# A change to a kernel

A Trainium2 kernel in raw Bass. Each change is traced through the code before it is run; then its result is given, and at the end why.

## The inputs

The reference program's inputs, by name, type and shape:

~~~text
L0_attn_x: float32 [16, 512, 128]
L0_attn_gate_w: float32 [8, 128]
L0_attn_q_w: float32 [128, 128]
L0_attn_k_w: float32 [8, 128, 128]
L0_attn_v_w: float32 [8, 128, 128]
L0_attn_fmq1_w: float32 [16, 16]
L0_attn_fmq2_w: float32 [16, 16]
L0_attn_fmk1_w: float32 [16, 16]
L0_attn_fmk2_w: float32 [16, 16]
L0_attn_norm_w: float32 [16]
L0_attn_o_w: float32 [128, 128]
L0_ffn_lin0_w: float32 [128, 128]
L0_ffn_lin0_b: float32 [128]
L0_ffn_swi1_w1: float32 [128, 128]
L0_ffn_swi1_b1: float32 [128]
L0_ffn_swi1_w2: float32 [128, 128]
L0_ffn_swi1_b2: float32 [128]
L0_ffn_gate_w: float32 [8, 128]
L0_ffn_exp_w1: float32 [8, 128, 128]
L0_ffn_exp_w3: float32 [8, 128, 128]
L0_ffn_exp_w2: float32 [8, 128, 128]
L0_ffn_sh_w1: float32 [128, 256]
L0_ffn_sh_w3: float32 [128, 256]
L0_ffn_sh_w2: float32 [256, 128]
L0_ffn_lin1_w: float32 [128, 128]
L0_ffn_lin1_b: float32 [128]
L0_ffn_swi2_w1: float32 [128, 128]
L0_ffn_swi2_b1: float32 [128]
L0_ffn_swi2_w2: float32 [128, 128]
L0_ffn_swi2_b2: float32 [128]
L0_c: float32 [16, 128]
L0_wmod: float32 [128, 768]
~~~

## The kernel

This version passes the check below. Parts that the changes do not touch are left out, as marked.

~~~python
from contextlib import ExitStack
import concourse.bass as bass
from concourse import mybir
ALU = mybir.AluOpType
ACT = mybir.ActivationFunctionType
AX = mybir.AxisListType
F32 = mybir.dt.float32
F32R = mybir.dt.float32r
BF16 = mybir.dt.bfloat16
U32 = mybir.dt.uint32
I32 = mybir.dt.int32
P = 128
D = 128
NB = 16
S = 512
NT = S // P
TILES = NB * NT
E = 8
TOPA = 2
TOPF = 4
CAP = 256
H = 8
DK = 16
C = 64
NCH = CAP // C
ROW = 2 * D
G = NB * E
SH = 2
EPS = 1e-5
FAR = 1.0e6
LOW = -1.0e30
ZW = 1024
def bcast(ap, shape):
    return ap.to_broadcast(shape) if hasattr(ap, "to_broadcast") else ap.broadcast_to(shape)
def past(eng, semaphore, value):
    if not isinstance(value, int) or value > 0:
        eng.wait_ge(semaphore, value)
def adaln_block(nc, x, gate_wT, q_w, k_w, v_wT, fmT, norm_c, o_wT, lin0, lin0_b, s1w1, s1b1, s1w2, s1b2, fgateT,
                ew1, ew3, ew2, shw1, shw3, shw2, lin1, lin1_b, s2w1, s2b1, s2w2, s2b2, cT, wmod, out):
    ctx = ExitStack()
    with ctx:
        def sb(name, shape, dt=F32):
            return ctx.enter_context(nc.sbuf_tensor(name, shape, dt))
        def sem(name):
            return ctx.enter_context(nc.semaphore(name))
        hs = nc.dram_tensor("routed_rows", [G * CAP, ROW], F32, kind="Internal").ap()
        halves = hs.rearrange("r (k d) -> (r k) d", k=2)
        bank = [ctx.enter_context(nc.psum_tensor(f"bank{i}", [P, 512], F32)) for i in range(8)]
        PASSES = ((0, 0), (1, 0), (0, 1))
        x_all = sb("x_all", [P, TILES, D])
        hq = sb("hq", [P, TILES, ROW])
        ident = sb("ident", [P, P])
        identb = sb("identb", [P, P], BF16)
        headm = sb("headm", [P, P])
        parity = sb("parity", [P, 2])
        causal = sb("causal", [P, C])
        tri = sb("tri", [P, P], BF16)
        ones = sb("ones", [P, P], BF16)
        sel24 = sb("sel24", [3 * E, E, P], BF16)
        eslot = sb("eslot", [P, E])
        erow = sb("erow", [P, NB, E])
        mods = sb("mods", [P, 6, NB])
        gF = sb("gF", [P, E])
        mat = sb("mat", [P, 6, P])
        bias = sb("bias", [P, 6])
        w1s = sb("w1s", [P, E + SH, P])
# ... lines 67 to 80 stand in the diff
        gA = pb("gA", [P, E])
        ph = ExitStack()
        zero = ph.enter_context(nc.sbuf_tensor("zero", [P, 1, ZW], F32))
# ... lines 84 to 89 stand in the diff
        q_raw = ph.enter_context(nc.sbuf_tensor("q_raw", [P, P], F32))
        fm = ph.enter_context(nc.sbuf_tensor("fm", [P, 4, P], F32))
        cT_s = ph.enter_context(nc.sbuf_tensor("cT_s", [P, NB], F32))
        wmod_s = ph.enter_context(nc.sbuf_tensor("wmod_s", [P, 6 * P], F32))
        normc = ph.enter_context(nc.sbuf_tensor("normc", [P, 1], F32))
        sgn = ph.enter_context(nc.sbuf_tensor("sgn", [P, NB], F32))
        xh = ph.enter_context(nc.sbuf_tensor("xh", [P, 2, NT, D], F32))
        hT = ph.enter_context(nc.sbuf_tensor("hT", [P, 2, S], F32))
        q1s = ph.enter_context(nc.sbuf_tensor("q1s", [P, 2, S], F32))
        qT = ph.enter_context(nc.sbuf_tensor("qT", [P, 2, S], F32))
        tw = [ph.enter_context(nc.sbuf_tensor(f"tw{i}", [P, TILES, E], F32)) for i in range(4)]
        ta = [ph.enter_context(nc.sbuf_tensor(f"ta{i}", [P, TILES], F32)) for i in range(3)]
        selp = ph.enter_context(nc.sbuf_tensor("selp", [P, TILES, E], F32))
        selb = ph.enter_context(nc.sbuf_tensor("selb", [P, TILES, E], BF16))
        MASKS = 18
        NW0, NW1 = 7, 1 + 6 + 6 + 8
        EARLY = 2
        s_x = [sem(f"x_loaded{i}") for i in range(4)]
        s_w0 = sem("routing_weights_loaded")
        s_w1 = sem("other_weights_loaded")
        s_mask = sem("masks_made")
        s_zero = sem("zero_made")
        s_z = [sem("first_rows_zeroed"), sem("other_rows_zeroed")]
        s_silu = sem("c_silu")
        s_mod = sem("mod_product")
        s_fold = sem("kq_folded")
        s_wcopy = sem("folded_copied")
        s_bd = sem("features_masked")
        s_ch = sem("vector_chain")
        s_var = sem("variance_ready")
        s_sq = sem("deviation_ready")
        s_mods = sem("mods_ready")
        s_xh = sem("normalised")
        s_xT = sem("normalised_turned")
        s_hT = sem("modulated")
        s_qp = sem("q_products")
        s_q1 = sem("q1_copied")
        s_qf = sem("q_features")
        s_lgp = sem("logit_products")
        s_hb = sem("h_turned")
        s_hqh = sem("h_rows_kept")
        s_lg = sem("logits_kept")
        s_qb = sem("q_turned")
        s_hqq = sem("q_rows_kept")
        s_e0 = sem("exponent_in")
        s_e1 = sem("exponent_out")
        s_selb = sem("selection_ready")
        s_cnt = sem("counts_ready")
        def newton(dve, link, dev, var, y, t):
            link(dve.reciprocal(y, dev))
            link(dve.tensor_tensor(t, y, y, ALU.mult))
            link(dve.tensor_tensor(t, t, var, ALU.mult))
            link(dve.tensor_scalar(t, t, -0.5, 1.5, ALU.mult, ALU.add))
            link(dve.tensor_tensor(y, y, t, ALU.mult))
        def norm_stats(dve, link, var, t):
            link(dve.tensor_tensor(mean[:, :], stats[:, :, 1], stats[:, :, 4], ALU.add))
            link(dve.tensor_scalar(mean[:, :], mean[:, :], 0.5, None, ALU.mult))
            link(dve.tensor_tensor(t, stats[:, :, 1], stats[:, :, 4], ALU.subtract))
            link(dve.tensor_tensor(t, t, t, ALU.mult))
            link(dve.tensor_scalar(t, t, 0.25, EPS, ALU.mult, ALU.add))
# ... lines 150 to 161 stand in the diff
                xv = x.rearrange("b (i p) d -> p (b i) d", p=P)
                q = TILES // 4
                for n in range(4):
                    sp.dma_start(x_all[:, n * q:(n + 1) * q, :], xv[:, n * q:(n + 1) * q, :]).then_inc(s_x[n], 16)
                    if n == 0:
                        for dst, src in ((cT_s[:, :], cT), (wmod_s[:, :], wmod), (q_raw[:, :], q_w),
                                         (fm[:, :, :], fmT.rearrange("f k c -> k f c")), (gA[:, :], gate_wT),
                                         (normc[:, :], norm_c), (kw_raw[:, :, :], k_w.rearrange("e k c -> k e c"))):
                            sp.dma_start(dst, src).then_inc(s_w0, 16)
                zr = CAP * E * ROW // (P * ZW)
                def zero_rows(b):
                    sp.dma_start(hs[b * CAP * E:(b + 1) * CAP * E, :].rearrange("(p r) w -> p (r w)", p=P)
                                 .rearrange("p (r w) -> p r w", w=ZW),
                                 zero[:, :, :].to_broadcast([P, zr, ZW])).then_inc(s_z[b >= EARLY], 16)
                sp.wait_ge(s_zero, 1)
                for b in range(EARLY):
                    zero_rows(b)
                for n, src in enumerate((lin0, s1w1, s1w2, lin1, s2w1, s2w2)):
                    sp.dma_start(mat[:, n, :], src).then_inc(s_w1, 16)
                for n, src in enumerate((lin0_b, s1b1, s1b2, lin1_b, s2b1, s2b2)):
                    sp.dma_start(bias[:, n:n + 1], src).then_inc(s_w1, 16)
                for dst, src in ((oT[:, :], o_wT), (gF[:, :], fgateT), (vT[:, :, :], v_wT.rearrange("e c k -> c e k")),
                                 (w1s[:, 0:E, :], ew1.rearrange("e d h -> d e h")),
                                 (w3s[:, 0:E, :], ew3.rearrange("e d h -> d e h")),
                                 (w2s[:, 0:E, :], ew2.rearrange("e h d -> h e d")),
                                 (w1s[:, E:E + SH, :], shw1.rearrange("d (s h) -> d s h", s=SH)),
                                 (w3s[:, E:E + SH, :], shw3.rearrange("d (s h) -> d s h", s=SH)),
                                 (w2s[:, E:E + SH, :], shw2.rearrange("(s h) d -> h s d", s=SH))):
                    sp.dma_start(dst, src).then_inc(s_w1, 16)
                for b in range(EARLY, NB):
                    zero_rows(b)
                sp.wait_ge(s_z[0], 16 * EARLY)
                sp.wait_ge(s_z[1], 16 * (NB - EARLY))
            def steps(eng, step):
                for i in range(2):
                    step(i, i, i)
                with eng.Fori(1, NB // 2 - 1) as ii:
                    for u in range(2):
                        step(2 * ii + u, u, 2)
                for i in range(NB - 2, NB + 1):
                    step(i, i % 2, i)
            @block.gpsimd
            def _(pool):
                made = [0]
                def link(ins):
                    made[0] += 1
                    ins.then_inc(s_mask, 1)
                    pool.wait_ge(s_mask, made[0])
                pool.memset(zero[:, :, :], 0.0).then_inc(s_zero, 1)
                link(pool.memset(ident[:, :], 0.0))
                link(pool.affine_select(out=ident[:, :], in_=ident[:, :], compare_op=ALU.not_equal, fill=1.0, base=0,
                                        pattern=[[-1, P]], channel_multiplier=1))
                link(pool.tensor_copy(identb[:, :], ident[:, :]))
                link(pool.memset(headm[:, :], 1.0))
                hv = headm[:, :].rearrange("p (h d) -> p h d", d=DK)
                link(pool.affine_select(out=hv, in_=hv, compare_op=ALU.is_ge, fill=0.0, base=0,
                                        pattern=[[-DK, H], [0, DK]], channel_multiplier=1))
                link(pool.affine_select(out=hv, in_=hv, compare_op=ALU.is_ge, fill=0.0, base=DK - 1,
                                        pattern=[[DK, H], [0, DK]], channel_multiplier=-1))
                link(pool.memset(causal[:, :], 1.0))
                link(pool.affine_select(out=causal[:, :], in_=causal[:, :], compare_op=ALU.is_ge, fill=0.0, base=C,
                                        pattern=[[1, C]], channel_multiplier=-1))
                link(pool.affine_select(out=causal[0:C, :], in_=causal[0:C, :], compare_op=ALU.is_ge, fill=0.0,
                                        base=0, pattern=[[1, C]], channel_multiplier=-1))
                link(pool.memset(tri[:, :], 1.0))
                link(pool.affine_select(out=tri[:, :], in_=tri[:, :], compare_op=ALU.is_ge, fill=0.0, base=0,
                                        pattern=[[-1, P]], channel_multiplier=1))
                link(pool.memset(ones[:, :], 1.0))
# ... lines 230 to 233 left out
                link(pool.iota(eslot[:, :], [[-1, E]], base=E, channel_multiplier=0,
# ... lines 235 to 245 left out
            def _(act):
# ... lines 247 to 249 left out
                act.activation(q1T[:, :], bank[6][:, 0:P], ACT.Copy).then_inc(s_wcopy, 1)
                act.activation(q2T[:, :], bank[6][:, P:2 * P], ACT.Copy).then_inc(s_wcopy, 1)
# ... lines 252 to 279 left out
            def _(pe):
# ... lines 281 to 298 left out
                def step(i, u, at):
# ... lines 300 to 316 left out
                    if at < NB:
                        pe.wait_ge(s_hT, i + 1)
                        past(pe, s_qf, i - 1)
                        pe.matmul(bank[2 + 2 * u][:, :], q1T[:, :], hT[:, u, :], start=True, stop=True)
                        pe.matmul(bank[3 + 2 * u][:, :], q2T[:, :], hT[:, u, :], start=True,
# ... lines 322 to 336 left out
            def _(dve):
                count = [0]
                def link(ins):
                    count[0] += 1
                    ins.then_inc(s_ch, 1)
                    dve.wait_ge(s_ch, count[0])
                def stats_of(n):
                    q = TILES // 4
# ... lines 345 to 352 left out
                for f in range(4):
                    ins = dve.tensor_tensor(fm[:, f, :], fm[:, f, :], headm[:, :], ALU.mult)
                ins.then_inc(s_bd, 1)
# ... lines 356 to 358 left out
                for j in (1, 4):
                    link(dve.tensor_scalar(mods[:, j, :], mods[:, j, :], 1.0, None, ALU.add))
                for j in (2, 5):
                    link(dve.tensor_scalar(sgn[:, :], mods[:, j, :], 0.0, 2.0, ALU.is_ge, ALU.mult))
                    link(dve.tensor_scalar(sgn[:, :], sgn[:, :], -1.0, None, ALU.add))
# ... lines 364 to 374 left out
                def normalise(b, u):
                    past(dve, s_xT, b - 1)
                    for k in range(NT):
                        t = b * NT + k
                        ins = dve.tensor_scalar(xh[:, u, k, :], x_all[:, t, :], mean[:, bass.ds(t, 1)],
                                                rstd[:, bass.ds(t, 1)], ALU.subtract, ALU.mult)
                    ins.then_inc(s_xh, 1)
                def step(i, u, at):
                    if at < NB - 1:
                        normalise(i + 1, 1 - u)
                    if at:
                        dve.wait_ge(s_lgp, i)
                        dve.tensor_copy(lg[:, bass.ds((i - 1) * NT, NT), :],
# ... lines 388 to 395 left out
                for par in range(2):
                    link(dve.tensor_reduce(parity[:, par:par + 1],
                                           headm[:, :].rearrange("p (h r) -> p h r", r=2 * DK)[:, :, par * DK],
                                           AX.X, ALU.add))
# ... lines 400 to 402 left out
                one, two, left, t = (v[:, :, :] for v in (tw[0], tw[1], tw[3], tw[2]))
                m = ta[0][:, :]
                pick(dve, link, lg[:, :, :], one, t, m)
                link(dve.scalar_tensor_tensor(out=left, in0=one, scalar=LOW, in1=lg[:, :, :], op0=ALU.mult, op1=ALU.add))
                pick(dve, link, left, two, t, m)
                link(dve.tensor_reduce(m, lg[:, :, :], AX.X, ALU.max))
                link(dve.tensor_tensor(t, lg[:, :, :], m.unsqueeze(2).to_broadcast([P, TILES, E]), ALU.subtract))
                dve.sem_inc(s_e0, 1)
                link(dve.tensor_tensor(left, one, two, ALU.add))
                link(dve.tensor_copy(selb[:, :, :], left))
                dve.sem_inc(s_selb, 1)
                dve.wait_ge(s_e1, 1)
                link(dve.tensor_tensor(t, t, left, ALU.mult))
                link(dve.tensor_reduce(m, t, AX.X, ALU.add))
                link(dve.reciprocal(ta[1][:, :], m))
                link(dve.tensor_tensor(t, t, ta[1][:, :].unsqueeze(2).to_broadcast([P, TILES, E]), ALU.mult))
                dve.wait_ge(s_cnt, 1)
                cnt = lg[:, :, :]
                cb = lg[:, :, :].rearrange("p (b i) e -> p b i e", i=NT)
                tot = left.rearrange("p (b i) e -> p b i e", i=NT)
                link(dve.tensor_copy(cnt, bank[0][:, :].rearrange("p (t e) -> p t e", e=E)))
                link(dve.tensor_copy(left, bank[1][:, :].rearrange("p (t e) -> p t e", e=E)))
                for i in range(NT - 2, -1, -1):
                    link(dve.tensor_tensor(cb[:, :, i, :], cb[:, :, i, :], tot[:, :, i + 1, :], ALU.add))
                    if i:
                        link(dve.tensor_tensor(tot[:, :, i, :], tot[:, :, i, :], tot[:, :, i + 1, :], ALU.add))
                keep = left
# ... lines 430 to 432 left out
                for s, oh in enumerate((one, two)):
                    link(dve.tensor_tensor(oh, oh, keep, ALU.mult))
                    kept, row = ta[1][:, :], ta[2][:, :]
                    link(dve.tensor_reduce(kept, oh, AX.X, ALU.add))
                    prod = selp[:, :, :]
                    link(dve.tensor_tensor(prod, oh, t, ALU.mult))
                    link(dve.tensor_reduce(wslot[:, :, s], prod, AX.X, ALU.add))
                    link(dve.tensor_tensor(prod, oh, cnt, ALU.mult))
                    link(dve.tensor_reduce(row, prod, AX.X, ALU.add))
                    link(dve.tensor_scalar(idxg[:, :, s], row, 2.0, None, ALU.mult))
                    link(dve.tensor_scalar(kept, kept, -FAR, FAR, ALU.mult, ALU.add))
                    link(dve.tensor_tensor(row, row, kept, ALU.add))
                    link(dve.tensor_copy(idxs[:, :, s], row))
        ph.close()
        ph = ExitStack()
        def tb(name, shape, dt=F32):
            return ph.enter_context(nc.sbuf_tensor(name, shape, dt))
        RING = 4
# ... lines 451 to 453 left out
        rows = tb("rows", [P, RING, 2, ROW])
        hparts = tb("hparts", [P, 2, 2, 2 * P], F32R)
        turned = tb("turned", [P, RING, 2, 2 * P])
        k1s = tb("k1s", [P, 2 * P])
        kx = tb("kx", [P, NCH, 2, C])
        kr = tb("kr", [P, NCH - 1, P])
        vx = tb("vx", [P, 2, NCH, 4, 2, DK])
        att = tb("att", [P, NCH, 4, C])
        qx = tb("qx", [P, 2, NCH, 4, C])
        oTs = tb("oTs", [P, 2 * P])
        st = tb("st", [P, 3, P])
        ob = tb("ob", [P, 2, 2, P])
        s_scat = sem("rows_scattered")
        s_ld = [sem(f"rows_loaded{i}") for i in range(RING)]
        s_t = sem("rows_turned")
        s_te = sem("turned_copied")
        s_tl = sem("turned_low_part")
        s_qa = sem("q_split_upper")
        s_qd = sem("q_split_lower")
        s_k = sem("k_products")
        s_ke = sem("k1_copied")
        s_kf = sem("k_features")
        s_kt = sem("k_turned")
        s_kte = sem("k_rows_copied")
        s_v = sem("values_ready")
        s_ve = sem("values_copied")
        s_vz = sem("zeros_between")
        s_s = sem("scores_ready")
        s_a = sem("scores_masked")
        s_st = sem("states_ready")
        s_stm = sem("states_masked")
        s_ste = sem("states_summed")
        s_o = sem("attended")
        s_oc = sem("attended_copied")
        s_ot = sem("attended_turned")
        s_oe = sem("attended_rows_ready")
        s_os = [sem("attended_stored0"), sem("attended_stored1")]
        gst = tb("gst", [P, NT * TOPA, D])
        gidx = tb("gidx", [P, NT * TOPA], U32)
        NV = NT * H + NT
        var = tb("var", [P, NV])
        inv = tb("inv", [P, NV])
        tmp = tb("tmp", [P, NV])
        jt = tb("jt", [P, S])
        jh = tb("jh", [P, S])
        jm = tb("jm", [P, S])
        js = tb("js", [P, S])
        h2 = tb("h2", [P, S])
        bst = tb("bst", [P, NT, 6])
        mv = tb("mv", [P, NT, 2])
        s_g = sem("rows_gathered")
        s_cc = sem("combine_chain")
        s_on = sem("heads_normalised")
        s_onT = sem("heads_turned")
        s_onc = sem("heads_copied")
        s_y = sem("projected")
        s_yc = sem("gated")
        s_yT = sem("gated_turned")
        s_x2 = sem("residual_added")
        s_ne = sem("norm_variance")
        s_nc = sem("deviation_chain")
        s_fx = sem("ff_normalised")
        s_fT = sem("ff_turned")
        s_fh = sem("ff_modulated")
        s_l0 = sem("ff_linear")
        s_l0c = sem("ff_linear_copied")
        s_w1 = sem("ff_gate_product")
        s_sg = sem("ff_gate")
        s_w2 = sem("ff_up_product")
        s_h2 = sem("ff_hidden")
# ... lines 524 to 529 stand in the diff
            for b in range(LAG):
                batch(b, b)
            with eng.Fori(LAG, NB - 2) as b:
# ... lines 533 to 538 stand in the diff
            @block.gpsimd
            def _(pool):
                def scatter_tile(rows_of, places):
                    pool.indirect_dma_start(hs, bass.IndirectOffsetOnAxis(places, 0), rows_of, None,
                                            bounds_check=G * CAP - 1, oob_is_err=False).then_inc(s_scat, 16)
                def scatter_early(b):
                    past(pool, s_scat, 16 * NT * TOPA * b)
                    for i in range(NT):
                        for s in range(TOPA):
                            t = b * NT + i
                            scatter_tile(hq[:, t, :], idxs[:, t, s:s + 1])
                def scatter(b):
                    pool.wait_ge(s_scat, 16 * NT * TOPA * b)
                    pool.tensor_copy(srow[:, :, :], hq[:, bass.ds(b * NT, NT), :])
                    pool.tensor_copy(sidx[:, :], idxs[:, bass.ds(b * NT, NT), :]
                                     .rearrange("p i s -> p (i s)"))
                    pool.drain()
                    for i in range(NT):
                        for s in range(TOPA):
                            k = i * TOPA + s
                            scatter_tile(srow[:, i, :], sidx[:, k:k + 1])
                def gather(b):
                    for i in range(2):
                        pool.wait_ge(s_os[i], 16 * (E // 2) * (b + 1))
                    past(pool, s_onT, b)
                    pool.tensor_copy(gidx[:, :], idxg[:, bass.ds(b * NT, NT), :].rearrange("p i s -> p (i s)"))
                    pool.drain()
                    for k in range(NT * TOPA):
                        pool.indirect_dma_start(gst[:, k, :], None, halves,
                                                bass.IndirectOffsetOnAxis(gidx[:, k:k + 1], 0),
                                                bounds_check=2 * G * CAP - 1, oob_is_err=False).then_inc(s_g, 16)
                def batch(b, at):
                    if there(at - 1):
                        gather(b - 1)
                    if there(at + EARLY):
                        scatter(b + EARLY)
                    if there(at - 3):
                        pool.wait_ge(s_h2, b - 2)
                        pool.tensor_copy(h_all[:, bass.ds((b - 3) * NT, NT), :],
                                         h2[:, :].rearrange("p (i d) -> p i d", d=D)).then_inc(s_hk, 1)
                for b in range(EARLY):
                    scatter_early(b)
                rounds(pool, batch, NB + LAG)
                pool.wait_ge(s_scat, 16 * NT * TOPA * NB)
            @block.sync
            def _(sp):
                hv = hs.rearrange("(g a p) w -> g p a w", a=2, p=P)
                ov = hs[:, 0:D].rearrange("(g a p) d -> g p a d", a=2, p=P)
                def load(g, slot):
                    sp.dma_start(rows[:, slot, :, :], hv[g]).then_inc(s_ld[slot], 16)
                def batch(b, at):
                    last = at == NB - 1
                    for e in range(E):
                        g = b * E + e
                        if not last or e < E - AHEAD - RING:
                            sp.wait_ge(s_t, g + AHEAD + 1)
                            if e == E - AHEAD - RING:
                                sp.wait_ge(s_scat, 16 * NT * TOPA * (b + 2))
                            load(g + AHEAD + RING, (e + AHEAD) % RING)
                        sp.wait_ge(s_oe, g + 1)
                        sp.dma_start(ov[g], ob[:, e % 2, :, :]).then_inc(s_os[e % 2], 16)
                sp.wait_ge(s_scat, 16 * NT * TOPA)
                for e in range(RING):
                    load(e, e)
                for e in range(AHEAD):
                    sp.wait_ge(s_t, e + 1)
                    load(RING + e, e)
                rounds(sp, batch, NB)
# ... lines 607 to 609 left out
            def _(act):
# ... lines 611 to 615 left out
                def split_q(n, e):
                    for p in (0, 1):
                        r = slice(32 * p, 32 * p + 32)
                        ins = act.activation(qx[r, e % 2, :, p, :],
                                             turned[r, e % RING, 1, :].rearrange("r (n t) -> r n t", t=C), ACT.Copy)
                    ins.then_inc(s_qa, 1)
# ... lines 622 to 625 left out
                def keep_values(n, e):
                    act.wait_ge(s_v, n + 1)
                    for par in range(2):
                        r = slice(par * C, (par + 1) * C)
                        ins = act.activation(vx[r, e % 2, :, :, par, :],
                                             bank[6][r, 0:NCH * C].rearrange("r (n p d) -> r n p d", n=NCH, d=DK),
                                             ACT.Copy)
                    ins.then_inc(s_ve, 1)
# ... lines 634 to 696 left out
            def _(pe):
                def turn(n, e, b):
                    pe.wait_ge(s_ld[e % RING], 16 * (b * (E // RING) + e // RING + 1))
                    for part in range(2):
                        for a in range(2):
                            mm = pe.transpose(bank[2][:, part * 2 * P + a * P:part * 2 * P + (a + 1) * P],
                                              rows[:, e % RING, a, part * D:(part + 1) * D], ident[:, :])
# ... lines 704 to 763 left out
                def turn_job(src):
                    for i in range(NT):
                        mm = pe.transpose(bank[3][:, i * P:(i + 1) * P], src[:, i, :], ident[:, :])
                    return mm
                def by_tile(src):
                    return src[:, :].rearrange("p (i d) -> p i d", d=D)
                def product(w, src):
                    return pe.matmul(bank[3][:, :], w, src, start=True, stop=True)
                def step(b, at, e):
# ... lines 773 to 799 left out
                    elif e == 7 and there(at - 2):
                        pe.wait_ge(s_fx, b - 1)
                        if there(at - 3):
                            pe.wait_ge(s_rlc, b - 2)
# ... lines 804 to 835 left out
            def _(dve):
                def k_features(n):
                    dve.wait_ge(s_ke, n + 1)
                    for par in range(2):
                        ins = dve.scalar_tensor_tensor(
# ... lines 841 to 843 left out
                    ins.then_inc(s_kf, 1)
# ... lines 845 to 848 left out
                def split_q(n, e):
                    dve.wait_ge(s_te, n + 1)
                    for p in (2, 3):
                        r = slice(32 * p, 32 * p + 32)
                        ins = dve.tensor_copy(qx[r, e % 2, :, p, :],
                                              turned[r, e % RING, 1, :].rearrange("r (n t) -> r n t", t=C))
                    ins.then_inc(s_qd, 1)
                def mask_scores(g, a):
                    dve.wait_ge(s_s, 2 * g + a + 1)
                    dve.tensor_tensor(att[:, 2 * a:2 * a + 2, :, :].rearrange("k n p t -> k (n p) t"),
                                      bank[a][:, :].rearrange("k (x t) -> k x t", t=C),
                                      causal[:, :].unsqueeze(1).to_broadcast([P, 8, C]), ALU.mult).then_inc(s_a, 1)
                def sum_states(g, step):
                    if step == 0:
                        dve.wait_ge(s_st, g + 1)
                        dve.tensor_tensor(st[:, :, :], bank[7][:, 0:3 * P].rearrange("p (n d) -> p n d", d=P),
                                          headm[:, :].unsqueeze(1).to_broadcast([P, 3, P]), ALU.mult).then_inc(s_stm, 1)
                    else:
                        dve.wait_ge(s_stm, 2 * g + step)
                        dve.tensor_tensor(st[:, step, :], st[:, step, :], st[:, step - 1, :],
                                          ALU.add).then_inc(s_stm if step == 1 else s_ste, 1)
                COMBINE = 5
                CHAIN = 10
                def combine(b, e):
                    def link(n, ins):
                        ins.then_inc(s_cc, 1)
                        dve.wait_ge(s_cc, COMBINE * b + n)
                    gv = gst[:, :, :].rearrange("p (i s) d -> p i s d", s=TOPA)
                    o = gv[:, :, 0, :]
                    if e == 4:
                        dve.wait_ge(s_g, 16 * NT * TOPA * (b + 1))
                        w = wslot[:, bass.ds(b * NT, NT), :].rearrange("p i s -> p (i s)").unsqueeze(2)
                        link(1, dve.tensor_tensor(gst[:, :, :], gst[:, :, :], w.to_broadcast([P, NT * TOPA, D]),
                                                  ALU.mult))
                        link(2, dve.tensor_tensor(o, o, gv[:, :, 1, :], ALU.add))
                        link(3, dve.tensor_tensor(gv[:, :, 1, :], o, o, ALU.mult))
                    elif e == 5:
                        v = var[:, 0:NT * H]
                        link(4, dve.tensor_reduce(v.rearrange("p (i h) -> p i h", h=H),
                                                  gv[:, :, 1, :].rearrange("p i (h d) -> p i h d", d=DK), AX.X, ALU.add))
                        link(5, dve.tensor_scalar(v, v, 1.0 / DK, EPS, ALU.mult, ALU.add))
                    elif e == 7:
                        r = inv[:, 0:NT * H].rearrange("p (i h) -> p i h", h=H)
                        dve.tensor_tensor(gv[:, :, 1, :].rearrange("p i (h d) -> p i h d", d=DK),
                                          o.rearrange("p i (h d) -> p i h d", d=DK),
                                          r.unsqueeze(3).to_broadcast([P, NT, H, DK]), ALU.mult).then_inc(s_on, 1)
                def invert(b, at, e):
                    r = slice(0 if there(at - 1) else NT * H, NV if there(at - 2) else NT * H)
                    y, v, t = inv[:, r], var[:, r], tmp[:, r]
                    def link(n, ins):
                        ins.then_inc(s_nc, 1)
                        dve.wait_ge(s_nc, CHAIN * (b - 1) + n)
                    if e == 5:
                        link(1, dve.tensor_scalar(y.bitcast(I32), v.bitcast(I32), -0.5, float(0x5f3759df), ALU.mult,
                                                  ALU.add))
                    for k in ((0,) if e == 5 else (1, 2)):
                        link(3 * k + 2, dve.tensor_tensor(t, y, y, ALU.mult))
                        link(3 * k + 3, dve.scalar_tensor_tensor(out=t, in0=t, scalar=-0.5, in1=v, op0=ALU.mult,
                                                                 op1=ALU.mult))
                        link(3 * k + 4, dve.scalar_tensor_tensor(out=y, in0=t, scalar=1.5, in1=y, op0=ALU.add,
                                                                 op1=ALU.mult))
                def step(b, at, e):
                    if e == 2 and there(at - 2):
                        dve.wait_ge(s_yT, b - 1)
                        xb = x_all[:, bass.ds((b - 2) * NT, NT), :]
                        dve.tensor_tensor(xb, bank[3][:, :].rearrange("p (i d) -> p i d", d=D), xb,
                                          ALU.add).then_inc(s_x2, 1)
                        dve.drain()
                        for i in range(NT):
                            dve.bn_stats(bst[:, i, :], x_all[:, (b - 2) * NT + i, :])
                        dve.drain()
                        for i in range(NT):
                            dve.bn_aggr(mv[:, i, :], bst[:, i, :])
                        dve.drain()
                        dve.tensor_scalar(var[:, NT * H:NV], mv[:, :, 1], EPS, None, ALU.add).then_inc(s_ne, 1)
                        dve.wait_ge(s_ne, b - 1)
                    elif e == 5 and there(at - 3):
                        dve.wait_ge(s_w2, b - 2)
                        dve.wait_ge(s_sg, b - 2)
                        past(dve, s_hk, b - 3)
                        past(dve, s_rl, b - 3)
                        dve.scalar_tensor_tensor(out=h2[:, :], in0=bank[3][:, :], scalar=bias[:, 2:3], in1=js[:, :],
                                                 op0=ALU.add, op1=ALU.mult).then_inc(s_h2, 1)
                    elif e == 6:
                        if there(at - 3):
                            dve.wait_ge(s_rl, b - 2)
                            dve.tensor_copy(lg[:, bass.ds((b - 3) * NT, NT), :],
                                            bank[3][:, 0:NT * E].rearrange("p (i e) -> p i e", e=E)).then_inc(s_rlc, 1)
                        if there(at - 2):
                            past(dve, s_h2, b - 2)
                            for i in range(NT):
                                ins = dve.tensor_scalar(js[:, i * D:(i + 1) * D], x_all[:, (b - 2) * NT + i, :],
# ... lines 941 to 950 stand in the diff
                            mask_scores(g, 0)
                            mask_scores(g, 1)
                            sum_states(g, 0)
                            sum_states(g, 1)
                            sum_states(g, 2)
                            if not last or e < E - 1:
                                split_q(g + 1, e + 1)
                                k_features(g + 1)
                        if e == 5:
                            step(b, at, e)
                        if there(at - 1) and e >= 4:
                            combine(b - 1, e)
                        if e in (5, 6) and (there(at - 1) or there(at - 2)):
                            invert(b, at, e)
                        if e != 5:
                            step(b, at, e)
                dve.memset(vx[:, :, :, :, :, :], 0.0)
                dve.memset(qx[:, :, :, :, :], 0.0).then_inc(s_vz, 1)
                dve.wait_ge(s_vz, 1)
                split_q(0, 0)
                low_h(0, 0)
                k_features(0)
                rounds(dve, batch, NB + LAG)
        ph.close()
        pa.close()
        pf = ExitStack()
        w24 = pf.enter_context(nc.sbuf_tensor("w24", [P, TILES, 3 * E], BF16))
        w1p = pf.enter_context(nc.sbuf_tensor("w1p", [P, 2, E + SH, P], F32R))
        w3p = pf.enter_context(nc.sbuf_tensor("w3p", [P, 2, E + SH, P], F32R))
        w2p = pf.enter_context(nc.sbuf_tensor("w2p", [P, 2, E + SH, P], F32R))
        ph = ExitStack()
        fw = [tb(f"fw{i}", [P, TILES, E]) for i in range(4)]
        fa = [tb(f"fa{i}", [P, TILES]) for i in range(2)]
        s_c2 = sem("router_chain")
        s_x0 = sem("router_exponent_in")
        s_x1 = sem("router_exponent_out")
        s_wh = sem("high_parts")
        with nc.Block() as block:
            @block.gpsimd
            def _(pool):
                for n, (w, parts) in enumerate(((w1s, w1p), (w3s, w3p), (w2s, w2p))):
                    pool.wait_ge(s_wh, n + 1)
                    pool.tensor_tensor(parts[:, 1, :, :], w[:, :, :], parts[:, 0, :, :], ALU.subtract)
            @block.scalar
            def _(act):
                for w, parts in ((w1s, w1p), (w3s, w3p), (w2s, w2p)):
                    act.activation(parts[:, 0, :, :], w[:, :, :], ACT.Copy).then_inc(s_wh, 1)
                act.wait_ge(s_x0, 1)
                act.activation(fw[2][:, :, :], fw[2][:, :, :], ACT.Exp).then_inc(s_x1, 1)
            @block.vector
            def _(dve):
                count = [0]
                def link(ins):
                    count[0] += 1
                    ins.then_inc(s_c2, 1)
# ... lines 1006 to 1024 stand in the diff
                for part in range(3):
                    piece = w24[:, :, part * E:(part + 1) * E]
                    link(dve.tensor_copy(piece, w))
                    if part < 2:
                        link(dve.tensor_tensor(w, w, piece, ALU.subtract))
        ph.close()
        ph = ExitStack()
        wst = tb("wst", [P, 2, NT, 3 * E], BF16)
        wTs = tb("wTs", [3 * E, 2, S], BF16)
        hp = tb("hp", [P, 2, 2, S], F32R)
        eg = tb("eg", [P, 2, S])
        ep = tb("ep", [P, 2, S])
        epp = tb("epp", [P, 2, 2, S], F32R)
        ys = tb("ys", [P, S])
        l1 = tb("l1", [P, S])
        tg = tb("tg", [P, S])
        t2 = tb("t2", [P, S])
        t3 = tb("t3", [P, S])
        fin = tb("fin", [P, 2, NT, D])
        TAIL = (2, 4, 6, 8)
        NU = E + SH
        s_hl = sem("hidden_parts")
        s_ws = sem("weights_staged")
        s_wt = sem("weights_turned")
        s_wtc = sem("weights_copied")
        s_eg = sem("expert_products")
        s_es = sem("expert_gate")
        s_eu = sem("expert_gated")
        s_ep = sem("expert_hidden")
        s_eh = sem("expert_hidden_high")
        s_el = sem("expert_hidden_low")
        s_ey = sem("expert_sum_parts")
        s_yk = sem("expert_sum_copied")
        s_t1 = sem("tail_linear")
        s_t1c = sem("tail_linear_copied")
        s_t2 = sem("tail_gate_product")
        s_t2c = sem("tail_gate")
        s_t3 = sem("tail_up_product")
        s_t3c = sem("tail_hidden")
        s_t4 = sem("tail_scaled")
        s_t5 = sem("tail_turned")
        s_fin = sem("result_ready")
        s_out = [sem("result_stored0"), sem("result_stored1")]
        w_ps = bank[7][0:3 * E, 0:S // 2].bitcast(BF16)
        with nc.Block() as block:
            def pairs(eng, batch):
                for u in range(2):
                    batch(u, u, u == 0)
                with eng.Fori(1, NB // 2) as bb:
                    for u in range(2):
                        batch(2 * bb + u, u, False)
            @block.gpsimd
            def _(pool):
                def batch(b, u, first):
                    if u == 0:
                        pool.wait_ge(s_wt, b)
                    pool.tensor_copy(wst[:, u, :, :], w24[:, bass.ds(b * NT, NT), :]).then_inc(s_ws, 1)
                    past(pool, s_eg, NU * (b - 1))
                    h = h_all[:, bass.ds(b * NT, NT), :]
                    high, low = (hp[:, u, k, :].rearrange("p (i d) -> p i d", d=D) for k in range(2))
                    pool.tensor_copy(high, h)
                    pool.drain()
                    pool.tensor_tensor(low, h, high, ALU.subtract).then_inc(s_hl, 1)
                pairs(pool, batch)
            @block.sync
            def _(sp):
                ov = out.rearrange("b (i p) d -> b p i d", p=P)
# ... lines 1092 to 1102 left out
            def _(pe):
# ... lines 1104 to 1146 left out
                def batch(b, u, first):
                    turn_weights(b, u, first)
                    for n in range(NU):
# ... lines 1150 to 1156 left out
                        if n in TAIL and not first:
                            tail(b - 1, TAIL.index(n))
# ... lines 1159 to 1211 left out
            def _(dve):
# ... lines 1213 to 1237 left out
                def tail(b, u, step):
                    if step == 2:
                        dve.wait_ge(s_t3, b + 1)
                        dve.scalar_tensor_tensor(out=t2[:, :], in0=bank[7][:, :], scalar=bias[:, 5:6], in1=tg[:, :],
                                                 op0=ALU.add, op1=ALU.mult).then_inc(s_t3c, 1)
                    else:
                        dve.wait_ge(s_t5, b + 1)
                        dve.wait_ge(s_out[u], stored(b, u))
                        dve.tensor_tensor(fin[:, u, :, :], bank[7][:, :].rearrange("p (i d) -> p i d", d=D),
                                          x_all[:, bass.ds(b * NT, NT), :], ALU.add).then_inc(s_fin, 1)
# ... lines 1248 to 1260 left out
        ph.close()
        pf.close()
def kernel(**inputs):
# ... lines 1264 to 1283 left out
    for name, v in laid.items():
        arrays[f"in_{name}"] = np.ascontiguousarray(v)
        args[name] = nc.dram_tensor(f"in_{name}", v.shape, mybir.dt.from_np(v.dtype), kind="ExternalInput").ap()
# ... lines 1287 to 1290 left out
~~~

## The check

Each version is built for the chip and then run in the instruction-level simulator with its race detector on. The run must end, and the outputs must be finite and agree with the reference within bounds. A version can fail by a data race, a semaphore race, a deadlock, NaN or inf, wrong values, a read of memory that it has not written, or a refusal by the build. The simulator fills memory that was never written with NaN and refuses most reads of bytes that still belong to an earlier tile.

## Change 1, to the kernel above

~~~diff
--- before.py
+++ after.py
@@ -67,14 +67,13 @@
         w3s = sb("w3s", [P, E + SH, P])
         w2s = sb("w2s", [P, E + SH, P])
         lg = sb("lg", [P, TILES, E])
+        picked = sb("picked", [P, TILES, E], BF16)
         wslot = sb("wslot", [P, TILES, TOPA])
         idxs = sb("idxs", [P, TILES, TOPA], U32)
         idxg = sb("idxg", [P, TILES, TOPA], U32)
         pa = ExitStack()
         def pb(name, shape, dt=F32):
             return pa.enter_context(nc.sbuf_tensor(name, shape, dt))
-        q1T = pb("q1T", [P, P])
-        q2T = pb("q2T", [P, P])
         kp = pb("kp", [P, 2, 2, E, P], F32R)
         vT = pb("vT", [P, E, P])
         oT = pb("oT", [P, P])
@@ -84,6 +83,8 @@
         stats = ph.enter_context(nc.sbuf_tensor("stats", [P, TILES, 6], F32))
         mean = ph.enter_context(nc.sbuf_tensor("mean", [P, TILES], F32))
         rstd = ph.enter_context(nc.sbuf_tensor("rstd", [P, TILES], F32))
+        q1T = ph.enter_context(nc.sbuf_tensor("q1T", [P, P], F32))
+        q2T = ph.enter_context(nc.sbuf_tensor("q2T", [P, P], F32))
         k1T = ph.enter_context(nc.sbuf_tensor("k1T", [P, E, P], F32))
         k2T = ph.enter_context(nc.sbuf_tensor("k2T", [P, E, P], F32))
         kw_raw = ph.enter_context(nc.sbuf_tensor("kw_raw", [P, E, P], F32))
@@ -150,12 +151,22 @@
             link(dve.tensor_tensor(var, stats[:, :, 2], stats[:, :, 5], ALU.add))
             link(dve.scalar_tensor_tensor(out=var, in0=var, scalar=1.0 / D, in1=t, op0=ALU.mult, op1=ALU.add))
         def pick(dve, link, left, first, t, m):
+            n = left.shape[1]
             link(dve.tensor_reduce(m, left, AX.X, ALU.max))
-            mb = m.unsqueeze(2).to_broadcast([P, TILES, E])
+            mb = m.unsqueeze(2).to_broadcast([P, n, E])
             link(dve.tensor_tensor(t, left, mb, ALU.is_equal))
-            link(dve.tensor_tensor(t, t, eslot[:, :].unsqueeze(1).to_broadcast([P, TILES, E]), ALU.mult))
+            link(dve.tensor_tensor(t, t, eslot[:, :].unsqueeze(1).to_broadcast([P, n, E]), ALU.mult))
             link(dve.tensor_reduce(m, t, AX.X, ALU.max))
             link(dve.tensor_tensor(first, t, mb, ALU.is_equal))
+        def choose_next(dve, link, k, tiles, left, one, t, m):
+            src = lg[:, tiles, :] if k == 0 else left
+            pick(dve, link, src, one, t, m)
+            if k < TOPF - 1:
+                link(dve.scalar_tensor_tensor(out=left, in0=one, scalar=LOW, in1=src, op0=ALU.mult, op1=ALU.add))
+            if k == 0:
+                link(dve.tensor_copy(picked[:, tiles, :], one))
+            else:
+                link(dve.tensor_tensor(picked[:, tiles, :], picked[:, tiles, :], one, ALU.add))
         with nc.Block() as block:
             @block.sync
             def _(sp):
@@ -524,6 +535,7 @@
         s_rl = sem("router_products")
         s_rlc = sem("router_copied")
         s_hk = sem("ff_hidden_kept")
+        s_rk = sem("router_choices")
         h_all = hq[:, :, D:ROW]
         LAG = 3
         def rounds(eng, batch, end):
@@ -533,6 +545,8 @@
                 batch(b, LAG)
             for b in range(NB - 2, end):
                 batch(b, b)
+        CHOICES = ((NB + 1, 0), (NB + 1, 1), (NB + 1, 3), (NB + 2, 3))
+        CHOSEN = (NB - 2) * NT
         def there(at):
             return 0 <= at < NB
         with nc.Block() as block:
@@ -941,10 +955,22 @@
                                                         mv[:, i, 0:1], inv[:, NT * H + i:NT * H + i + 1], ALU.subtract,
                                                         ALU.mult)
                             ins.then_inc(s_fx, 1)
+                choices = [0]
+                def choose(k):
+                    def link(ins):
+                        choices[0] += 1
+                        ins.then_inc(s_rk, 1)
+                        dve.wait_ge(s_rk, choices[0])
+                    left, one, t = (rows[:, i, :, :].rearrange("p a w -> p (a w)").rearrange("p (n e) -> p n e", e=E)
+                                    [:, 0:CHOSEN] for i in range(3))
+                    m = rows[:, 3, 0, 0:CHOSEN]
+                    choose_next(dve, link, k, slice(0, CHOSEN), left, one, t, m)
                 def batch(b, at):
                     last = at == NB - 1
                     for e in range(E):
                         g = b * E + e
+                        if (at, e) in CHOICES:
+                            choose(CHOICES.index((at, e)))
                         if there(at):
                             if not last or e < E - 1:
                                 low_h(g + 1, e + 1)
@@ -1006,19 +1032,14 @@
                     dve.wait_ge(s_c2, count[0])
                 left, one, t, w = (v[:, :, :] for v in fw)
                 m = fa[0][:, :]
+                rest = slice(CHOSEN, TILES)
                 for k in range(TOPF):
-                    src = lg[:, :, :] if k == 0 else left
-                    pick(dve, link, src, one, t, m)
-                    link(dve.scalar_tensor_tensor(out=left, in0=one, scalar=LOW, in1=src, op0=ALU.mult, op1=ALU.add))
-                    if k == 0:
-                        link(dve.tensor_copy(w, one))
-                    else:
-                        link(dve.tensor_tensor(w, w, one, ALU.add))
+                    choose_next(dve, link, k, rest, left[:, rest], one[:, rest], t[:, rest], m[:, rest])
                 link(dve.tensor_reduce(m, lg[:, :, :], AX.X, ALU.max))
                 link(dve.tensor_tensor(t, lg[:, :, :], m.unsqueeze(2).to_broadcast([P, TILES, E]), ALU.subtract))
                 dve.sem_inc(s_x0, 1)
                 dve.wait_ge(s_x1, 1)
-                link(dve.tensor_tensor(w, w, t, ALU.mult))
+                link(dve.tensor_tensor(w, picked[:, :, :], t, ALU.mult))
                 link(dve.tensor_reduce(m, w, AX.X, ALU.add))
                 link(dve.reciprocal(fa[1][:, :], m))
                 link(dve.tensor_tensor(w, w, fa[1][:, :].unsqueeze(2).to_broadcast([P, TILES, E]), ALU.mult))
~~~

### Trace

1. Hunks in the diff's order.
   - Declarations: `picked` [P, 64, 8] BF16 is added for the whole kernel. `q1T` and `q2T` leave `pa` for the first `ph`.
   - `pick` takes its tile count from `left.shape[1]`. `choose_next` does one of the four choices over a slice of tiles and accumulates in `picked`.
   - Semaphore `s_rk` is added.
   - `CHOICES` and `CHOSEN = (NB - 2) * NT` are added.
   - Vector code gains `choose(k)`, with scratch in `rows` slots 0 to 3, called at the top of the e loop.
   - The router block's choice loop handles only tiles `rest`, and `w` becomes `picked` times `t`.

2. Does space hold? `picked` takes 64·8·2 = 1024 bytes per partition; `q1T` plus `q2T` are also 1024.
   - Second phase: net growth is nil.
   - First phase: about 126,400 bytes of lasting tensors, 21,024 in `pa` and 53,636 in `ph`, about 201,100.
   - Last phase: about 126,400 + 33,792 + 41,344, about 201,500.
   - The Trainium skill's SBUF page gives about 208 KiB usable, 212,992 bytes. Both fit by more than 11 KB.

3. Is `q1T` needed after the first `ph.close()`? ScalarE writes it from bank 6 in the first block, and `pe.matmul(bank[2 + 2 * u][:, :], q1T[:, :], ...)` reads it there. The printed second-phase lines take queries from `turned` and `qx`. Lines 704 to 763 of the PE are left out, but no printed line of that phase names `q1T`. Nothing printed contradicts the move.

4. When does `choose` run? `rounds` gives batches 0 to 2 with their own number, a loop with `at` = 3, then 14 to 18 unrolled. `CHOICES` is (17,0), (17,1), (17,3), (18,3), so each k from 0 to 3 runs once, in order, outside the loop. The Python counter `choices` is therefore right: k = 0 makes 5 + 1 + 1 = 7 increments of `s_rk`, each followed by its own wait. k = 1 and 2 make 7 each and k = 3 makes 6. Only VectorE increments and waits on it. No deadlock arises here.

5. Are the 56 tiles written by then? At `at`, e = 6 the copy goes to tiles `(b - 3) * NT`. At `at` = 16 that is 13·4 = 52, so tiles 52 to 55. With earlier trips, tiles 0 to 55 have been issued before (17,0). `CHOSEN` = 14·4 = 56 matches. The copy at (17,6) goes to 56..59 and at (18,6) to 60..63, both outside the slice.

6. Shapes of the scratch. `rows[:, i, :, :]` is [P, 2, 256], flattened to 512 and viewed as [64, 8]. The first 56 give 448 of 512 floats. `m` is `rows[:, 3, 0, 0:56]`, inside a row of 256. Slots 0, 1, 2 and 3 do not overlap. Every operand is SBUF with partition start 0, and the BF16/F32 mix of `picked` with `one` resembles the existing `w` and `piece` subtraction. Values are 0 or 1, exact in BF16.

7. Is `rows` free? Its last loads are groups 124 to 127. PE waits for `s_ld` before turning them, and its scores for group 127 come from those turned rows. VectorE waits at `mask_scores(127, a)` for `s_s` up to 256, at `at` = 15. The Trainium skill's TensorE page says matmuls complete in program order, so the transposes that read `rows` are finished. No printed load follows group 127. The reuse closes on `dve.wait_ge(s_s, 2 * g + a + 1)`. Slots 0 to 2 keep `left` between (17,0) and (18,3); no printed line rewrites them.

8. Is the first read of `lg` in `choose(0)` ordered after the last copy? The producer, at (16,6), is `dve.tensor_copy(lg[:, bass.ds((b - 3) * NT, NT), :], ...).then_inc(s_rlc, 1)`, the 14th increment. The VectorE stream after it is:
   - `past(dve, s_h2, b - 2)`, which is `s_h2 >= 14`. That increment is from VectorE's own product at (16,5), issued before the copy, so it says nothing of the copy.
   - four `tensor_scalar` into `js`, the last incrementing `s_fx`, with no wait.
   - (16,7): `combine(15, 7)`, one `tensor_tensor` incrementing `s_on`, with no wait. `step` has no branch for e = 7, and `invert` runs only at 5 and 6.
   - (17,0): `choose(0)` is called before anything else. Its first instruction is `link(dve.tensor_reduce(m, left, AX.X, ALU.max))` with `left` = `lg[:, 0:56, :]`. The wait of `link` comes after the instruction, not before.

9. Does another engine carry the order? PE waits `s_rlc` at (16,7) through `pe.wait_ge(s_rlc, b - 2)`, which is 14. VectorE takes no wait on PE between the copy and the reduce, so that edge does not come back. No `drain` lies between either; the nearest later one is in `step` at (17,2).

10. Does queue order suffice? The Trainium skill's VectorE page says the flush between instructions does not make a same-engine read-after-write safe and that a semaphore is what AWS's compiler asks for. It also reports that one intervening operation removed the stale data on silicon, and here five intervene. Bytes on silicon would then likely be right; an ordering through a semaphore is still absent. The printed code orders its other close pairs explicitly: `dve.wait_ge(s_ne, b - 1)` after writing `var`, `dve.drain()` between `x_all` and `bn_stats`, `dve.wait_ge(s_vz, 1)` after the memsets. A detector that counts only waits and drains sees tiles 52 to 55 written and read unordered.

11. Are the earlier tiles covered? The copy at (15,6) precedes the linked `invert` steps at (16,5) and (16,6). Those waits cover later instructions of the same in-order engine, so tiles up to 51 are ordered. Only the batch-13 copy is open.

12. The router block. It is a new `nc.Block`, after the second block's end. `rest` = 56..63, and `left[:, rest]`, `one[:, rest]`, `t[:, rest]` and `m[:, rest]` have 8 tiles, matching `n`. `m` is then rewritten whole by the reduce of `lg`. `t` is rewritten whole before `sem_inc(s_x0, 1)`. `picked` has tiles 0..55 from `choose` and 56..63 here, so `w`'s product reads no unwritten byte. `w` is fully written by that product.

13. Weighing. Space, shapes, indices, scratch reuse and values close. One access stays open: `lg` tiles 52 to 55, written at (16,6) and read at (17,0) by the same engine with no drain and no wait that covers the write between. It is a structural gap on every schedule, though five intervening instructions make stale bytes unlikely and the detector may accept that. The forecast is a data race on `lg`, met at the first reduce of `choose(0)`.

Verdict before the run: it fails with a data race (chance of passing: 37 in 100).

### Result

The version failed with a data race.

~~~text
RaceCondition: Single-core race (core 0)
READ(lg) without proper synchronization with prior op WRITE(lg) which is DVE instruction #2014, but this READ is only synchronized with DVE instructions through #2013.
Prior Instruction I-7520 : DVE TensorCopy wait:S[router_products]>=14 out=[dt.float32@lg_set+416:[[512, 128], [1, 32]]] in=[dt.float32@bank3_set:[[512, 128], [1, 32]]]  update:S[router_copied]++1
Current Instruction I-7527 : DVE TensorReduce out=[dt.float32@rows_set+1536:[[2048, 128], [1, 56]]] in=[dt.float32@lg_set:[[512, 128], [8, 56], [1, 8]]] op=AluOpType.max axis=AxisListType.X  update:S[router_choices]++1
~~~

## Trying a fix

Step 8 found it: I-7520 writes `lg` from element 416, tile 52, and increments `router_copied`; I-7527 reads 56 tiles. DVE is ordered only through #2013, not #2014. The first choice needs a wait on that copy's count, 14, which covers all its `lg` reads.

~~~diff
--- before.py
+++ after.py
@@ -965,4 +965,6 @@
                                     [:, 0:CHOSEN] for i in range(3))
                     m = rows[:, 3, 0, 0:CHOSEN]
+                    if k == 0:
+                        dve.wait_ge(s_rlc, NB - 2)
                     choose_next(dve, link, k, slice(0, CHOSEN), left, one, t, m)
                 def batch(b, at):
~~~

At (17, 0) exactly 14 copies have been issued, so the wait ends and covers I-7520; the fifteenth increment comes from VectorE at (17, 6), after the wait. Later choices take `left` from `rows`, ordered by `link`. No space is added. The remaining risk is a hidden race on the reused `rows`, whose transposes the `s_s` wait should cover, or a second-phase use of `q1T` in left-out lines; both seem unlikely. Chance of passing: 91 in 100.

The patched version passed the check.

The run confirms the one added wait together with the whole change in the simulator; the patched version was not run on a chip. The patch cures the fault: `dve.wait_ge(s_rlc, NB - 2)` runs once, before the first read of `lg` in `choose(0)`. It gives up no part of the change, only the freedom of that reduce to start before VectorE's own copy completes.

## Why change 1 failed

The rule comes from the message: a read must be synchronised with the earlier write, on one engine too. In `link` the wait follows the instruction, so it orders what comes later and never the first read of a chain.

Before the change, the router's choices read `lg` only in the later `nc.Block`, after the block with the copies.

On a chip (not run) the bytes are likely right: the Trainium skill's VectorE page measures that one intervening DVE operation removes such a stale read, and five intervene, though it also says that the DRAIN alone does not make the read safe.

The trace in hindsight. The forecast was right, by the right cause. Steps 8 to 10 decided it. Recounted: 14 increments, tile 52 at offset 416, five operations between, 56 tiles, 7, 7, 7 and 6 links, and the space totals. One sentence is false, in step 7, without effect on the verdict: `left` is slot 0 alone, and each `choose` rewrites slots 1 and 2 as `one` and `t`. Steps 10 and 13 left open whether the detector accepts five intervening operations; the message settles that it does not. The "through #2013" also agrees with step 11, that only this last copy was open. Step 3 rested partly on left-out PE lines, and step 7's free `rows` slots on an order that the patched version bears out in the simulator only. The trace named no second fault, and the run of the patched version showed none.

To carry over. When a read moves from a later block into the block whose same engine writes those bytes, look, between the write and the first read, for a drain or for a wait that covers that write (the wait on `s_h2` stood there and did not cover it); a chaining helper that waits after each instruction does not order the first one.
